# A change to a kernel

A Trainium2 kernel in raw Bass. Each change is traced through the code before it is run; then its result is given, and at the end why.

## The reference

~~~python
import numpy as np
import jax
import jax.numpy as jnp
def _softmax(x, axis=-1):
    return jax.nn.softmax(x, axis=axis)
def _gelu(x):
    return jax.nn.gelu(x, approximate=True)
def _silu(x):
    return jax.nn.silu(x)
def _sigmoid(x):
    return jax.nn.sigmoid(x)
def _layernorm(x, axis=-1, eps=1e-05):
    m = jnp.mean(x, axis=axis, keepdims=True)
    v = jnp.var(x, axis=axis, keepdims=True)
    return (x - m) / jnp.sqrt(v + eps)
def _scatter_add(tgt, idx, src, axis=0):
    return tgt.at[idx].add(src)
def _segment_sum(src, seg, n):
    return jax.ops.segment_sum(src, seg, n)
kernel_name = 'mk_adj_resnorm_d1_adj_r2_442dab'
def setup_inputs(seed: int=0):
    np.random.seed(seed)
    _w = jnp.asarray
    def _rec_inputs():
        import jax
        import jax.numpy as jnp
        _gk = jax.random.key(seed)
        x = -9.806e-05 + 1 * jax.random.normal(jax.random.fold_in(_gk, 1), (4096, 128), jnp.float32)
        _a = jax.random.bernoulli(jax.random.fold_in(_gk, 2), 0.000976562, (4096, 4096))
        _a = jnp.logical_or(_a, jnp.swapaxes(_a, -1, -2))
        _a = jnp.logical_or(_a, jnp.eye(4096, dtype=bool))
        adj = _a.astype(jnp.int32)
        return (x, adj)
    x, adj = _rec_inputs()
    def _L0_gnn_setup():
        import jax, jax.numpy as jnp
        import numpy as np
        NEG_INF = -9000000000000000.0
        LEAKY_SLOPE = 0.2
        key = jax.random.key(seed)
        k1, k2, k3, k4 = jax.random.split(key, 4)
        N, dim = (2048, 128)
        hidden = jax.random.normal(k1, (N, dim), dtype=jnp.float32)
        adj = jax.random.randint(k2, (N, N), 0, 5)
        W = jax.random.normal(k3, (4, dim), dtype=jnp.float32) * (1.0 / np.sqrt(dim))
        b = jax.random.normal(k4, (4,), dtype=jnp.float32) * 0.01
        return {'hidden': hidden, 'adj': adj, 'W': W, 'b': b}
    _L0_gnn_all = _L0_gnn_setup()
    _L0_gnn_in = {k: v for k, v in _L0_gnn_all.items() if k in ('W', 'b')}
    del _L0_gnn_all
    return {'x': x, 'adj': adj, 'L0_gnn_W': _L0_gnn_in['W'], 'L0_gnn_b': _L0_gnn_in['b']}
def reference(x, adj, L0_gnn_W, L0_gnn_b):
    import jax
    import jax.numpy as jnp
    def _L0_gnn_ref(hidden, adj, W, b):
        import jax, jax.numpy as jnp
        import numpy as np
        NEG_INF = -9000000000000000.0
        LEAKY_SLOPE = 0.2
        hw = hidden[None, :, :] * W[:, None, :]
        e = jnp.einsum('knd,md->knm', hw, hidden) + b[:, None, None]
        e = jax.nn.leaky_relu(e, negative_slope=LEAKY_SLOPE)
        neg = jnp.asarray(NEG_INF, dtype=e.dtype)
        alpha = jnp.where(adj == 1, e[0], neg)
        alpha = jnp.where(adj == 2, e[1], alpha)
        alpha = jnp.where(adj == 3, e[2], alpha)
        alpha = jnp.where(adj == 4, e[3], alpha)
        alpha = jax.nn.softmax(alpha, axis=-1)
        return alpha @ hidden
    x = _layernorm(x + _L0_gnn_ref(x, adj, L0_gnn_W, L0_gnn_b), axis=-1)
    return x
_drawn_inputs = setup_inputs
def setup_inputs(seed=0):
    import zlib
    import numpy as np
    out = dict(_drawn_inputs(seed))
    spreads = {}
    factors = {'L0_gnn_b': 50.318}
    for name, (base, spread) in spreads.items():
        noise = np.random.default_rng([zlib.crc32(name.encode()), seed]).standard_normal(out[name].shape)
        drawn = base * np.exp(spread * noise) if base else spread * noise
        out[name] = jnp.asarray(drawn.astype(out[name].dtype))
    for name, factor in factors.items():
        out[name] = (out[name] * factor).astype(out[name].dtype)
    return out
~~~

## The kernel

This version passes the check below. Parts that the changes do not touch are left out, as marked.

~~~python
import concourse.bass as bass
from concourse import mybir
from contextlib import ExitStack
P = 128
BANK = 512
SLOPE = 0.2
EPS = 1e-5
NEG = -9000000000000000.0
BIG = 2.0 ** 63
X_SCALE = 16.0
XW_SCALE = 64.0
PROB_SCALE = 4096.0
SCORE_SCALE = X_SCALE * XW_SCALE
KINK = 1.0 / SLOPE - 1.0
TINY_SUM = 1e-30
FLAG_SCORE = 1e15
FLAG_PART = 32768.0
UNITS = 8
def graph_attention(nc, x_d, adj_d, w_d, b_d, out_d):
    f32, f16, bf16, i32 = mybir.dt.float32, mybir.dt.float16, mybir.dt.bfloat16, mybir.dt.int32
    ALU, ACT, AX = mybir.AluOpType, mybir.ActivationFunctionType, mybir.AxisListType
    N, D = x_d.shape
    HEADS = w_d.shape[0]
    TILES = N // P
    PAIRS = TILES // 2
    HALF = 2 * BANK
    QUARTERS = N // HALF
# ... lines 28 to 30 left out
    adj_tiles = adj_d.rearrange("(t p) m -> p t m", p=P)
    out_tiles = out_d.rearrange("(t p) d -> p t d", p=P)
    ctx = ExitStack()
    with ctx:
        def sb(name, shape, dt):
            return ctx.enter_context(nc.sbuf_tensor(name, shape, dt))
        def ps(name, shape, dt):
            return ctx.enter_context(nc.psum_tensor(name, shape, dt))
        def sem(name):
            return ctx.enter_context(nc.semaphore(name))
# ... lines 41 to 43 left out
        xT_hi = sb("xT_hi", [P, N], f16)
        xT_lo = sb("xT_lo", [P, N], f16)
        xwT_hi = sb("xwT_hi", [P, N], f16)
        xwT_lo = sb("xwT_lo", [P, N], f16)
        adj = sb("adj", [P, 2, N], i32)
        mask = sb("mask", [P, 2, N], bf16)
        relu = sb("relu", [P, 2, HALF], f32)
        probs = sb("probs", [P, 2, N], f32)
# ... lines 52 to 57 stand in the diff
        relu_bias = sb("relu_bias", [P, 1], f32)
        kink_bias = sb("kink_bias", [P, 1], f32)
        chunk_max = sb("chunk_max", [P, 2, QUARTERS], f32)
        row_max = sb("row_max", [P, TILES], f32)
        max_part = sb("max_part", [P, 2], f32)
        max_kink = sb("max_kink", [P, 2], f32)
        shift = sb("shift", [P, 2], f32)
# ... lines 65 to 71 left out
        var_eps = sb("var_eps", [P, 2], f32)
        rstd = sb("rstd", [P, 2], f32)
        offset = sb("offset", [P, 2], f32)
# ... lines 75 to 84 stand in the diff
        work_ps = ps("work_ps", [P, 4, BANK], f32)
        trans_ps = work_ps[:, 0:3, :]
        mixed_ps = work_ps[:, 3, :]
        x_loaded = [sem(f"x_loaded{c}") for c in range(QUARTERS)]
        w_loaded = sem("w_loaded")
# ... lines 90 to 95 stand in the diff
        xT_hi_ready = sem("xT_hi_ready")
        xT_split = sem("xT_split")
        xwT_hi_begun = sem("xwT_hi_begun")
        xwT_begun = sem("xwT_begun")
# ... lines 100 to 106 stand in the diff
        mask_ready = sem("mask_ready")
        scores_ready = sem("scores_ready")
        masked_ready = sem("masked_ready")
        relu_ready = sem("relu_ready")
        leaky_ready = sem("leaky_ready")
        last_leaky_ready = sem("last_leaky_ready")
        max_kept = sem("max_kept")
        max_part_ready = sem("max_part_ready")
        max_kink_ready = sem("max_kink_ready")
        shift_ready = sem("shift_ready")
# ... lines 117 to 129 left out
        offset_ready = sem("offset_ready")
        norm_ready = sem("norm_ready")
# ... lines 132 to 138 stand in the diff
        g_adj = sem("g_adj")
        g_xw = sem("g_xw")
# ... lines 141 to 150 left out
        g_norm = sem("g_norm")
        g_stored = sem("g_stored")
# ... lines 153 to 158 stand in the diff
            return isinstance(tile, int) and tile < n
        def over_pairs(eng, pair, peeled, drained=2):
            for j in range(peeled):
                pair(j)
            with eng.Fori(peeled, PAIRS) as j:
                pair(j)
            for j in range(PAIRS, PAIRS + drained):
                pair(j)
        def set_up_ps(c):
            return work_ps[:, 2 * (c % 2):2 * (c % 2) + 2, :].rearrange("p a b -> p (a b)")
# ... lines 169 to 174 stand in the diff
        LAST_LEAKY_LAG = 11
        T_LAG = 13
        HI_LAG = T_LAG
        LO_LAG = T_LAG + 1
# ... lines 179 to 186 stand in the diff
        def _(sp):
            n = TILES // QUARTERS
# ... lines 189 to 197 stand in the diff
                    i = 2 * j + s
                    if exists(i) and not first(i, 2):
                        sp.wait_ge(mask_ready, QUARTERS * i - QUARTERS)
                        sp.dma_start(adj[:, s, :], adj_tiles[:, bass.ds(i, 1), :]).then_inc(adj_loaded[s], 16)
                    k = i - STORE_LAG
                    if exists(k):
                        store(k, 1 - s)
            def store(k, s):
                sp.wait_ge(norm_ready, k + 1)
                sp.dma_start(out_tiles[:, bass.ds(k, 1), :], normed[:, s, :]).then_inc(stored[s], 16)
            over_pairs(sp, pair, peeled=3, drained=3)
            for s in range(2):
                sp.wait_ge(stored[s], 16 * PAIRS)
            sp.wait_ge(flag_ready, 1)
            general = sp.value_load(flag_word[0:1, 0:1], min_val=0, max_val=1)
            with sp.If(general > 0):
                with sp.Fori(0, TILES) as t:
                    sp.dma_start(adj[:, 0, :], adj_tiles[:, bass.ds(t, 1), :]).then_inc(g_adj, 16)
                    sp.wait_ge(g_norm, t + 1)
                    sp.dma_start(out_tiles[:, bass.ds(t, 1), :], normed[:, 0, :]).then_inc(g_stored, 16)
                sp.wait_ge(g_stored, 16 * TILES)
            sp.nop()
        @block.gpsimd
        def _(pool):
            nc.gpsimd.memset(ident[:, :], 0.0).then_inc(cleared, 1)
            nc.gpsimd.memset(minus_half[:, :], -0.5).then_inc(cleared, 1)
            nc.gpsimd.memset(xparts[:, :, 2 * D:2 * D + 1], X_SCALE).then_inc(ones_ready, 1)
# ... lines 225 to 235 stand in the diff
                settled(pool)
                nc.gpsimd.tensor_scalar(mask[:, s, cols], adj[:, s, cols], -1.0, BIG,
                                        ALU.add, ALU.mult).then_inc(mask_ready, 1)
            def leaky(i, s, c):
                part = probs[:, s, HALF * c:HALF * c + HALF]
                pool.wait_ge(relu_ready, QUARTERS * i + c + 1)
                nc.gpsimd.tensor_tensor(part, part, relu[:, c % 2, :], ALU.add).then_inc(leaky_ready, 1)
            def deviation(i, s):
                pool.wait_ge(var_ready, i + 1)
                settled(pool)
                nc.gpsimd.tensor_scalar(var_eps[:, s:s + 1], mean_var[:, s, 1:2], EPS, None,
                                        ALU.add).then_inc(eps_added, 1)
                pool.wait_ge(eps_added, i + 1)
                nc.gpsimd.tensor_tensor(rstd[:, s:s + 1], var_eps[:, s:s + 1], minus_half[:, :],
# ... lines 250 to 281 stand in the diff
            with pool.If(general > 0):
                for s in range(2):
                    pool.wait_ge(stored[s], 16 * PAIRS)
                with pool.Fori(0, TILES) as t:
                    pool.wait_ge(g_var, t + 1)
                    settled(pool)
                    nc.gpsimd.tensor_scalar(var_eps[:, 0:1], mean_var[:, 0, 1:2], EPS, None,
                                            ALU.add).then_inc(g_pool, 1)
# ... lines 290 to 299 left out
        def _(pe):
            def make_xT(c):
                pe.wait_ge(x_loaded[c], 16)
                if c >= 2:
                    pe.wait_ge(xT_split, c - 1)
                if c == 2:
                    pe.wait_ge(xwT_split, 1)
                elif c == 3:
                    pe.wait_ge(xwT_kept, 1)
                for k in range(HALF // P):
                    last = nc.tensor.transpose(set_up_ps(c)[:, P * k:P * k + P], x[:, HALF // P * c + k, :],
                                               ident[:, :])
                last.then_inc(xT_ready, 1)
# ... lines 313 to 317 left out
            def scores(j, r):
                off, u = back(r, 0)
# ... lines 320 to 329 left out
                if h == 0 and not (isinstance(i, int) and QUARTERS * i + c < 2):
                    pe.wait_ge(masked_ready, QUARTERS * i + c - 1)
                out = score_ps[:, c % 2, h * BANK:h * BANK + BANK]
                cols = slice(u * BANK, u * BANK + BANK)
# ... lines 334 to 341 stand in the diff
                    pe.wait_ge(xwT_hi_begun, 1)
                if c >= 2:
                    pe.wait_ge(masked_ready, c - 1)
                halves = [(score_ps[:, c % 2, h * BANK:h * BANK + BANK],
                           slice(HALF * c + BANK * h, HALF * c + BANK * h + BANK)) for h in range(2)]
                for out, cols in halves:
                    nc.tensor.matmul(out, xwT_hi[:, 0:P], xT_hi[:, cols], start=True, stop=False)
                if c == 0:
                    pe.wait_ge(xwT_begun, 1)
                for out, cols in halves:
# ... lines 352 to 367 stand in the diff
                    pe.wait_ge(low_ready, UNITS * i + g - (2 if g >= 3 else 4 if g == 2 else 1))
                for k in range(BLOCKS):
                    m = g * BANK + k * P
                    last = nc.tensor.transpose(trans_ps[:, g % 3, P * k:P * k + P], probs[:, off % 2, m:m + P],
# ... lines 372 to 378 stand in the diff
                if g == 1:
                    if not first(i):
# ... lines 381 to 383 left out
            def mix_unit(i, g):
# ... lines 385 to 389 left out
                for k in range(BLOCKS):
# ... lines 391 to 395 left out
                    last = nc.tensor.matmul(mixed_ps[:, D:2 * D + 1], lo, xparts[:, m, D:2 * D + 1], start=False,
                                            stop=(m == TILES - 1), skip_group_check=True)
                last.then_inc(mixed, 1)
            def pair(j):
                for r in range(2 * UNITS):
# ... lines 401 to 410 stand in the diff
            general = pe.value_load(flag_word[0:1, 0:1], min_val=0, max_val=1)
            with pe.If(general > 0):
                for c in range(QUARTERS):
# ... lines 414 to 419 left out
                pe.wait_ge(g_xT, QUARTERS)
# ... lines 421 to 444 left out
        def _(act):
# ... lines 446 to 451 left out
            def xT_high(c):
                act.wait_ge(xT_ready, c + 1)
                nc.scalar.activation(xT_hi[:, HALF * c:HALF * c + HALF], set_up_ps(c), ACT.Copy,
                                     scale=X_SCALE).then_inc(xT_hi_ready, 1)
            def keep_xwT(c):
                act.wait_ge(xT_split, c + 1)
                nc.scalar.activation(xwT_scaled[:, HALF * c:HALF * c + HALF], set_up_ps(c), ACT.Copy,
                                     scale=w_scaled[:, :]).then_inc(xwT_kept, 1)
            def xwT_high(c):
                if c == 0:
                    act.wait_ge(xwT_begun, 1)
                    nc.scalar.activation(xwT_hi[:, P:HALF], set_up_ps(0)[:, P:HALF], ACT.Copy,
                                         scale=w_scaled[:, :]).then_inc(xwT_hi_ready, 1)
                else:
                    cols = slice(HALF * c, HALF * c + HALF)
                    act.wait_ge(xwT_kept, c)
                    nc.scalar.activation(xwT_hi[:, cols], xwT_scaled[:, cols], ACT.Copy).then_inc(xwT_hi_ready, 1)
            def x_high(c):
                rows = slice(TILES // QUARTERS * c, TILES // QUARTERS * (c + 1))
                act.wait_ge(x_loaded[c], 16)
                nc.scalar.activation(xparts[:, rows, D:2 * D], x[:, rows, :], ACT.Copy, scale=X_SCALE)\
                    .then_inc(xparts_hi, 1)
            x_high(0)
            xT_high(0)
# ... lines 476 to 501 stand in the diff
                off, u = back(r, EXP_LAG)
                i = 2 * j + off
                if u % 2 or not exists(i):
                    return
# ... lines 506 to 520 stand in the diff
                act.wait_ge(transposed, UNITS * i + g + 1)
                if not (isinstance(i, int) and UNITS * i + g < 4):
                    act.wait_ge(mixed, UNITS * i + g - 3)
                nc.scalar.activation(probT_hi[:, g % 4, :], trans_ps[:, g % 3, :], ACT.Copy,
                                     scale=PROB_SCALE).then_inc(high_ready, 1)
            def do_norm(j, r):
                off, u = back(r, NORM_LAG)
# ... lines 528 to 534 left out
                nc.scalar.activation(normed[:, s, :], y[:, s, :], ACT.Identity, bias=offset[:, s:s + 1],
                                     scale=rstd[:, s:s + 1]).then_inc(norm_ready, 1)
            def pair(j):
                for r in range(2 * UNITS):
                    do_high(j, r)
# ... lines 540 to 552 stand in the diff
            act.wait_ge(flag_ready, 1)
            general = act.value_load(flag_word[0:1, 0:1], min_val=0, max_val=1)
            with act.If(general > 0):
                for c in range(QUARTERS):
# ... lines 557 to 559 left out
                with act.Fori(0, TILES) as t:
                    act.wait_ge(g_alpha, t + 1)
                    nc.scalar.activation(probs[:, 0, :], probs[:, 0, :], ACT.Exp, bias=shift[:, 0:1],
                                         accum_out=part_sum[:, 0:1]).then_inc(g_probs, 1)
# ... lines 564 to 570 left out
        def _(dve):
            dve.wait_ge(w_loaded, 16)
            nc.vector.tensor_scalar(w_scaled[:, :], w_col[:, 0:1], SLOPE * XW_SCALE, None, ALU.mult).then_inc(bias_ready, 1)
            dve.wait_ge(bias_ready, 1)
            def split_xT(c):
                cols = slice(HALF * c, HALF * c + HALF)
                dve.wait_ge(xT_hi_ready, c + 1)
                nc.vector.scalar_tensor_tensor(out=xT_lo[:, cols], in0=set_up_ps(c), scalar=X_SCALE,
                                               in1=xT_hi[:, cols], op0=ALU.mult, op1=ALU.subtract)\
                    .then_inc(xT_split, 1)
            def split_xwT(c):
                dve.wait_ge(xwT_hi_ready, c + 1)
                if c == 0:
                    nc.vector.scalar_tensor_tensor(out=xwT_lo[:, P:HALF], in0=set_up_ps(0)[:, P:HALF],
                                                   scalar=w_scaled[:, :], in1=xwT_hi[:, P:HALF],
                                                   op0=ALU.mult, op1=ALU.subtract).then_inc(xwT_split, 1)
                else:
# ... lines 588 to 619 stand in the diff
                dve.wait_ge(high_ready, UNITS * i + g + 1)
                if not (isinstance(i, int) and UNITS * i + g < 4):
                    dve.wait_ge(mixed, UNITS * i + g - 3)
# ... lines 623 to 632 stand in the diff
                dve.wait_ge(mask_ready, q + 1)
                if not first(i, 2):
                    dve.wait_ge(transposed, UNITS * i - 2 * UNITS + 2 * c + 2)
                dve.wait_ge(scores_ready, 2 * q + 2)
                if c:
                    dve.wait_ge(masked_ready, q)
                elif not first(i, 2):
                    dve.wait_ge(max_kept, i - 1)
                settled(dve)
                nc.vector.tensor_tensor_reduce(
                    out=probs[:, s, HALF * c:HALF * c + HALF], in0=score_ps[:, c % 2, :],
                    in1=mask[:, s, HALF * c:HALF * c + HALF],
                    scale=1.0, scalar=chunk_max[:, s, c - 1:c] if c else -3e38, op0=ALU.add, op1=ALU.max,
                    accum_out=chunk_max[:, s, c:c + 1]).then_inc(masked_ready, 1)
# ... lines 647 to 653 stand in the diff
                nc.vector.tensor_tensor(part, part, relu[:, 1, :], ALU.add).then_inc(last_leaky_ready, 1)
# ... lines 655 to 675 stand in the diff
                off, u = back(r, (MIX_LAG + 8, MIX_LAG + 8, MIX_LAG + 8, MIX_LAG + 9, MIX_LAG + 10, OFFSET_LAG)[step])
                i = 2 * j + off
                if u or not exists(i):
                    return
                s = off % 2
# ... lines 681 to 683 left out
                elif step == 1:
                    dve.wait_ge(inv_ready, i + 1)
                    nc.vector.scalar_tensor_tensor(out=y_hi[:, s, :], in0=mixed_ps[:, D:2 * D],
                                                   scalar=inv_sum[:, s:s + 1],
                                                   in1=x[:, bass.ds(i, 1), :].rearrange("p a d -> p (a d)"),
                                                   op0=ALU.mult, op1=ALU.add).then_inc(y_hi_ready, 1)
                elif step == 2:
# ... lines 691 to 693 left out
                    nc.vector.scalar_tensor_tensor(out=y[:, s, :], in0=mixed_ps[:, 0:D],
                                                   scalar=inv_sum[:, s:s + 1], in1=y_hi[:, s, :],
                                                   op0=ALU.mult, op1=ALU.add).then_inc(y_ready, 1)
# ... lines 697 to 699 left out
                elif step == 4:
                    dve.wait_ge(stats_ready, i + 1)
                    settled(dve)
                    nc.vector.bn_aggr(mean_var[:, s, :], stats[:, s, :]).then_inc(var_ready, 1)
                else:
# ... lines 705 to 732 stand in the diff
                    do_low(j, r)
                    do_tail(j, r, 1)
                    do_tail(j, r, 2)
                    do_tail(j, r, 3)
# ... lines 737 to 755 stand in the diff
            with dve.If(general > 0):
                dve.wait_ge(norm_ready, TILES)
                STEPS = HEADS + UNITS * (3 + 3 * HEADS) + 4
                with dve.Fori(0, TILES) as t:
# ... lines 760 to 765 left out
                    dve.wait_ge(g_xT, QUARTERS)
# ... lines 767 to 772 left out
                    for u in range(UNITS):
                        cols = slice(u * BANK, u * BANK + BANK)
# ... lines 775 to 822 left out
~~~

## The check

Each version is built for the chip and then run in the instruction-level simulator with its race detector on. The run must end, and the outputs must be finite and agree with the reference within bounds. A version can fail by a data race, a semaphore race, a deadlock, NaN or inf, wrong values, a read of memory that it has not written, or a refusal by the build. The simulator fills memory that was never written with NaN and refuses most reads of bytes that still belong to an earlier tile.

## Change 1, to the kernel above

~~~diff
--- before.py
+++ after.py
@@ -52,6 +52,7 @@
         probT_hi = sb("probT_hi", [P, 4, BANK], f16)
         probT_lo = sb("probT_lo", [P, 4, BANK], f16)
         ident = sb("ident", [P, P], f32)
+        ident_mask = sb("ident_mask", [P, P], bf16)
         w_col = sb("w_col", [P, HEADS], f32)
         b_all = sb("b_all", [P, HEADS], f32)
         w_scaled = sb("w_scaled", [P, 1], f32)
@@ -75,10 +76,13 @@
         warm = sb("warm", [P, 1], f32)
         minus_half = sb("minus_half", [P, 1], f32)
         normed = sb("normed", [P, 2, D], f32)
-        flag_parts = sb("flag_parts", [P, QUARTERS + 1], f32)
-        flag_scaled = sb("flag_scaled", [P, 2 * QUARTERS + 1], f32)
+        flag_parts = sb("flag_parts", [P, QUARTERS], f32)
+        flag_scaled = sb("flag_scaled", [P, 2 * QUARTERS], f32)
+        flag_range = sb("flag_range", [P, 1], f32)
+        flag_score = sb("flag_score", [P, 1], f32)
+        flag_both = sb("flag_both", [P, 1], f32)
         w_limit = sb("w_limit", [P, 2], f32)
-        flag_row = sb("flag_row", [P, 1], f32)
+        flag_wide = sb("flag_wide", [P, P], f32)
         flag_max = sb("flag_max", [P, 1], f32)
         flag_word = sb("flag_word", [P, 1], i32)
         score_ps = ps("score_ps", [P, 2, HALF], f32)
@@ -90,6 +94,7 @@
         b_loaded = sem("b_loaded")
         cleared = sem("cleared")
         ident_ready = sem("ident_ready")
+        ident_mask_ready = sem("ident_mask_ready")
         xparts_hi = sem("xparts_hi")
         xparts_ready = sem("xparts_ready")
         xT_ready = sem("xT_ready")
@@ -100,7 +105,7 @@
         xwT_kept = sem("xwT_kept")
         xwT_hi_ready = sem("xwT_hi_ready")
         xwT_split = sem("xwT_split")
-        adj_begun = sem("adj_begun")
+        adj_begun = [sem(f"adj_begun{s}") for s in range(2)]
         bias_ready = sem("bias_ready")
         passed = sem("passed")
         adj_loaded = [sem(f"adj_loaded{s}") for s in range(2)]
@@ -132,7 +137,9 @@
         stored = [sem(f"stored{s}") for s in range(2)]
         flag_step = sem("flag_step")
         flag_local = sem("flag_local")
-        flag_step_pool = sem("flag_step_pool")
+        flag_cleared = sem("flag_cleared")
+        flag_turned = sem("flag_turned")
+        flag_found = sem("flag_found")
         flag_ready = sem("flag_ready")
         g_transposed = sem("g_transposed")
         g_xT = sem("g_xT")
@@ -153,6 +160,14 @@
         block = ctx.enter_context(nc.Block())
         def back(r, lag):
             return (r - lag) // UNITS, (r - lag) % UNITS
+        def back_t(j, r, lag):
+            off, u = back(r, lag - 2)
+            i = 2 * j + off
+            if first(i) and exists(i):
+                return off, u
+            off, u = back(r, lag)
+            i = 2 * j + off
+            return (off, u) if not (first(i) and exists(i)) else (-2 * TILES, u)
         def exists(tile):
             return not isinstance(tile, int) or 0 <= tile < TILES
         def first(tile, n=1):
@@ -169,6 +184,9 @@
         def settled(eng):
             eng.sem_inc(passed, 1)
         WARM_UP = 10
+        HEAD = 2
+        HEAD_RELU_LAG = 2
+        HEAD_MASKED_LAG = 3
         MASKED_LAG = 2
         RELU_LAG = 3
         EXP_LAG = 10
@@ -179,8 +197,10 @@
         MIX_LAG = T_LAG + 2
         OFFSET_LAG = MIX_LAG + 16
         NORM_LAG = OFFSET_LAG
-        X_HIGH_AT = (11, 13)
-        X_LOW_AT = (11, 12, 14, 15)
+        X_HIGH_AT = (13, 15)
+        X_LOW_AT = (14, 15)
+        X_RANGE_AT = (3, 9, 13)
+        FLAGS_AT = (4, 5, 6, 10, 11)
         XWT_HIGH_AT = (1, 5, 9)
         XWT_LOW_AT = (7, 11, 15)
         @block.sync
@@ -189,9 +209,10 @@
             for c in range(QUARTERS):
                 sp.dma_start(x[:, n * c:n * c + n, :], x_rows[:, n * c:n * c + n, :]).then_inc(x_loaded[c], 16)
                 if c == 1:
-                    sp.dma_start(adj[:, 0, 0:N // 2], adj_tiles[:, 0, 0:N // 2]).then_inc(adj_begun, 16)
+                    sp.dma_start(adj[:, 0, 0:N // 2], adj_tiles[:, 0, 0:N // 2]).then_inc(adj_begun[0], 16)
             sp.dma_start(adj[:, 0, N // 2:N], adj_tiles[:, 0, N // 2:N]).then_inc(adj_loaded[0], 16)
-            sp.dma_start(adj[:, 1, :], adj_tiles[:, 1, :]).then_inc(adj_loaded[1], 16)
+            sp.dma_start(adj[:, 1, 0:N // 2], adj_tiles[:, 1, 0:N // 2]).then_inc(adj_begun[1], 16)
+            sp.dma_start(adj[:, 1, N // 2:N], adj_tiles[:, 1, N // 2:N]).then_inc(adj_loaded[1], 16)
             STORE_LAG = 5
             def pair(j):
                 for s in range(2):
@@ -225,11 +246,14 @@
             pool.wait_ge(cleared, 2)
             nc.gpsimd.affine_select(out=ident[:, :], in_=ident[:, :], compare_op=ALU.not_equal, fill=1.0, base=0,
                                     pattern=[[-1, P]], channel_multiplier=1).then_inc(ident_ready, 1)
+            pool.wait_ge(ident_ready, 1)
+            nc.gpsimd.tensor_copy(ident_mask[:, :], ident[:, :]).then_inc(ident_mask_ready, 1)
+            nc.gpsimd.memset(flag_wide[:, :], 0.0).then_inc(flag_cleared, 1)
             def make_mask(i, s, c):
                 cols = slice(HALF * c, HALF * c + HALF)
-                if first(i) and c < 2:
-                    pool.wait_ge(adj_begun, 16)
-                elif c == 0 or first(i):
+                if first(i, 2) and c < 2:
+                    pool.wait_ge(adj_begun[s], 16)
+                elif c == 0 or first(i, 2):
                     pool.wait_ge(adj_loaded[s], 8 * (i - s) + 16)
                 if not first(i, 2):
                     pool.wait_ge(masked_ready, QUARTERS * i - 2 * QUARTERS + c + 1)
@@ -250,32 +274,32 @@
                                         ALU.pow).then_inc(rstd_ready, 1)
             for c in range(QUARTERS):
                 make_mask(0, 0, c)
+            def keep_max(i, s):
+                pool.wait_ge(masked_ready, QUARTERS * i + QUARTERS)
+                settled(pool)
+                nc.gpsimd.tensor_copy(row_max[:, bass.ds(i, 1)],
+                                      chunk_max[:, s, QUARTERS - 1:QUARTERS]).then_inc(max_kept, 1)
             def pair(j):
                 for s in range(2):
                     i = 2 * j + s
                     for c in range(QUARTERS):
-                        if exists(i) and c < QUARTERS - 1:
-                            leaky(i, s, c)
-                        elif exists(i):
-                            pool.wait_ge(masked_ready, QUARTERS * i + QUARTERS)
-                            settled(pool)
-                            nc.gpsimd.tensor_copy(row_max[:, bass.ds(i, 1)],
-                                                  chunk_max[:, s, QUARTERS - 1:QUARTERS]).then_inc(max_kept, 1)
+                        if exists(i) and not first(i, HEAD):
+                            if c < QUARTERS - 1:
+                                leaky(i, s, c)
+                            else:
+                                keep_max(i, s)
                         if c == 1 and exists(i - 3):
                             deviation(i - 3, 1 - s)
                         if exists(i + 1):
                             make_mask(i + 1, 1 - s, c)
+                    if first(i, HEAD):
+                        keep_max(i, s)
             for j in range(3):
                 pair(j)
             with pool.Fori(3, PAIRS - 1) as j:
                 pair(j)
             for j in range(PAIRS - 1, PAIRS + 1):
                 pair(j)
-            pool.wait_ge(flag_local, 1)
-            nc.gpsimd.partition_all_reduce(flag_max[:, :], flag_row[:, :], P,
-                                           bass.bass_isa.ReduceOp.max).then_inc(flag_step_pool, 1)
-            pool.wait_ge(flag_step_pool, 1)
-            nc.gpsimd.tensor_scalar(flag_word[:, :], flag_max[:, :], 1.0, None, ALU.is_gt).then_inc(flag_ready, 1)
             deviation(TILES - 1, 1)
             pool.wait_ge(flag_ready, 1)
             general = pool.value_load(flag_word[0:1, 0:1], min_val=0, max_val=1)
@@ -334,8 +358,15 @@
                 rows = bass.ds(P * i, P)
                 nc.tensor.matmul(out, xwT_hi[:, rows], xT_hi[:, cols], start=True, stop=False)
                 nc.tensor.matmul(out, xwT_hi[:, rows], xT_lo[:, cols], start=False, stop=False)
-                nc.tensor.matmul(out, xwT_lo[:, rows], xT_hi[:, cols], start=False, stop=True)\
-                    .then_inc(scores_ready, 1)
+                if first(i, HEAD):
+                    nc.tensor.matmul(out, xwT_lo[:, rows], xT_hi[:, cols], start=False, stop=False)
+                    if h == 0:
+                        pe.wait_ge(mask_ready, QUARTERS * i + c + 1)
+                    nc.tensor.matmul(out, ident_mask[:, :], mask[:, off % 2, cols], start=False, stop=True)\
+                        .then_inc(scores_ready, 1)
+                else:
+                    nc.tensor.matmul(out, xwT_lo[:, rows], xT_hi[:, cols], start=False, stop=True)\
+                        .then_inc(scores_ready, 1)
             def first_scores(c):
                 pe.wait_ge(xT_hi_ready, c + 1)
                 if c == 0:
@@ -352,16 +383,21 @@
                     nc.tensor.matmul(out, xwT_lo[:, 0:P], xT_hi[:, cols], start=False, stop=False)
                 pe.wait_ge(xT_split, c + 1)
                 for out, cols in halves:
-                    nc.tensor.matmul(out, xwT_hi[:, 0:P], xT_lo[:, cols], start=False, stop=True)\
+                    nc.tensor.matmul(out, xwT_hi[:, 0:P], xT_lo[:, cols], start=False, stop=False)
+                if c == 0:
+                    pe.wait_ge(ident_mask_ready, 1)
+                pe.wait_ge(mask_ready, c + 1)
+                for out, cols in halves:
+                    nc.tensor.matmul(out, ident_mask[:, :], mask[:, 0, cols], start=False, stop=True)\
                         .then_inc(scores_ready, 1)
             def transposes(j, r):
-                off, g = back(r, T_LAG)
+                off, g = back_t(j, r, T_LAG)
                 i = 2 * j + off
                 if not exists(i):
                     return
-                if g == 0 and first(i):
-                    pe.wait_ge(xT_split, QUARTERS)
-                    pe.wait_ge(xwT_kept, QUARTERS - 1)
+                if first(i) and g in (0, 2):
+                    pe.wait_ge(xT_split, 3 + g // 2)
+                    pe.wait_ge(xwT_kept, 2 + g // 2)
                 if g % 2 == 0:
                     pe.wait_ge(probs_ready, QUARTERS * i + g // 2 + 1)
                 if g >= 3 or not first(i):
@@ -372,7 +408,7 @@
                                                ident[:, :])
                 last.then_inc(transposed, 1)
             def mix(j, r):
-                off, g = back(r, MIX_LAG)
+                off, g = back_t(j, r, MIX_LAG)
                 i = 2 * j + off
                 if not exists(i) or g == 0:
                     return
@@ -401,10 +437,13 @@
                     if isinstance(j, int) and j == 2 and r == 0:
                         pe.wait_ge(xwT_split, QUARTERS)
                     scores(j, r)
-                    if isinstance(j, int) and j == 0 and r == 3:
-                        make_xT(2)
-                        make_xT(3)
+                    if isinstance(j, int) and j == 0 and r in (1, 3):
+                        make_xT(2 + r // 2)
                     transposes(j, r)
+                    if isinstance(j, int) and j == PAIRS and r == 8:
+                        pe.wait_ge(flag_cleared, 1)
+                        pe.wait_ge(flag_local, 1)
+                        nc.tensor.transpose(score_ps[:, 0, 0:P], flag_wide[:, :], ident[:, :]).then_inc(flag_turned, 1)
                     mix(j, r)
             over_pairs(pe, pair, peeled=2)
             pe.wait_ge(flag_ready, 1)
@@ -476,26 +515,39 @@
             act.wait_ge(bias_ready, 1)
             nc.scalar.activation(xwT_hi[:, 0:P], set_up_ps(0)[:, 0:P], ACT.Copy, scale=w_scaled[:, :])\
                 .then_inc(xwT_hi_begun, 1)
+            x_high(1)
+            xwT_high(0)
             xT_high(1)
-            xwT_high(0)
             keep_xwT(1)
-            x_high(1)
+            def do_head_relu(j, r):
+                off, u = back(r, HEAD_RELU_LAG)
+                i = 2 * j + off
+                if u % 2 or not first(i, HEAD) or not exists(i):
+                    return
+                c = u // 2
+                q = QUARTERS * i + c
+                if q == 0:
+                    act.wait_ge(bias_ready, 3)
+                act.wait_ge(scores_ready, 2 * q + 2)
+                if q >= 2:
+                    act.wait_ge(masked_ready, q - 1)
+                nc.scalar.activation(relu[:, c % 2, :], score_ps[:, c % 2, :], ACT.Relu,
+                                     bias=relu_bias[:, :], scale=KINK).then_inc(relu_ready, 1)
             def do_relu(j, r):
                 off, u = back(r, RELU_LAG)
                 i = 2 * j + off
-                if u % 2 or not exists(i):
+                if u % 2 or first(i, HEAD) or not exists(i):
                     return
                 q = QUARTERS * i + u // 2
                 c = u // 2
-                if first(i) and c == 0:
-                    act.wait_ge(bias_ready, 3)
                 act.wait_ge(masked_ready, q + 1)
                 if c >= 2:
-                    act.wait_ge(leaky_ready, (QUARTERS - 1) * i + c - 1)
-                elif c == 1 and not first(i):
-                    act.wait_ge(last_leaky_ready, i)
-                elif not first(i):
-                    act.wait_ge(leaky_ready, (QUARTERS - 1) * i)
+                    act.wait_ge(leaky_ready, (QUARTERS - 1) * (i - HEAD) + c - 1)
+                elif not first(i, HEAD + 1):
+                    if c == 1:
+                        act.wait_ge(last_leaky_ready, i - HEAD)
+                    else:
+                        act.wait_ge(leaky_ready, (QUARTERS - 1) * (i - HEAD))
                 nc.scalar.activation(relu[:, c % 2, :], probs[:, off % 2, HALF * c:HALF * c + HALF], ACT.Relu,
                                      bias=relu_bias[:, :], scale=KINK).then_inc(relu_ready, 1)
             def do_exp(j, r):
@@ -506,15 +558,17 @@
                 s, c = off % 2, u // 2
                 if c == 0:
                     act.wait_ge(shift_ready, i + 1)
-                if c < QUARTERS - 1:
-                    act.wait_ge(leaky_ready, (QUARTERS - 1) * i + c + 1)
+                if first(i, HEAD):
+                    act.wait_ge(masked_ready, QUARTERS * i + c + 1)
+                elif c < QUARTERS - 1:
+                    act.wait_ge(leaky_ready, (QUARTERS - 1) * (i - HEAD) + c + 1)
                 else:
-                    act.wait_ge(last_leaky_ready, i + 1)
+                    act.wait_ge(last_leaky_ready, i - HEAD + 1)
                 part = probs[:, s, HALF * c:HALF * c + HALF]
                 nc.scalar.activation(part, part, ACT.Exp, bias=shift[:, s:s + 1],
                                      scale=1.0 / SCORE_SCALE).then_inc(probs_ready, 1)
             def do_high(j, r):
-                off, g = back(r, HI_LAG)
+                off, g = back_t(j, r, HI_LAG)
                 i = 2 * j + off
                 if not exists(i):
                     return
@@ -540,13 +594,14 @@
                     do_relu(j, r)
                     do_exp(j, r)
                     do_norm(j, r)
-                    if isinstance(j, int) and j == 0 and r in (5, 7):
-                        keep_xwT(r // 2)
+                    if isinstance(j, int) and j == 0 and r == 9:
+                        keep_xwT(2)
+                        keep_xwT(3)
+                    do_head_relu(j, r)
                     if isinstance(j, int) and j == 1 and r in XWT_HIGH_AT:
                         xwT_high(1 + XWT_HIGH_AT.index(r))
-                    if isinstance(j, int) and j == 0 and r == 3:
-                        xT_high(2)
-                        xT_high(3)
+                    if isinstance(j, int) and j == 0 and r in (3, 5):
+                        xT_high(2 + r // 4)
                     if isinstance(j, int) and j == 0 and r in X_HIGH_AT:
                         x_high(2 + X_HIGH_AT.index(r))
             over_pairs(act, pair, peeled=2)
@@ -588,32 +643,34 @@
                     cols = slice(HALF * c, HALF * c + HALF)
                     nc.vector.tensor_tensor(xwT_lo[:, cols], xwT_scaled[:, cols], xwT_hi[:, cols],
                                             ALU.subtract).then_inc(xwT_split, 1)
-            dve.wait_ge(xwT_hi_begun, 1)
-            split_xT(0)
-            nc.vector.scalar_tensor_tensor(out=xwT_lo[:, 0:P], in0=set_up_ps(0)[:, 0:P], scalar=w_scaled[:, :],
-                                           in1=xwT_hi[:, 0:P], op0=ALU.mult, op1=ALU.subtract)\
-                .then_inc(xwT_begun, 1)
-            split_xT(1)
             def do_x_low(c):
                 rows = slice(TILES // QUARTERS * c, TILES // QUARTERS * (c + 1))
                 dve.wait_ge(xparts_hi, c + 1)
                 nc.vector.scalar_tensor_tensor(out=xparts[:, rows, 0:D], in0=x[:, rows, :], scalar=X_SCALE,
                                                in1=xparts[:, rows, D:2 * D], op0=ALU.mult, op1=ALU.subtract)\
                     .then_inc(xparts_ready, 1)
-            def do_set_up(r):
-                if r == 1:
-                    dve.wait_ge(b_loaded, 16)
-                    nc.vector.tensor_scalar(kink_bias[:, :], b_all[:, 0:1], -KINK * SLOPE, None,
-                                            ALU.mult).then_inc(bias_ready, 1)
-                    nc.vector.tensor_scalar(relu_bias[:, :], b_all[:, 0:1], KINK * SLOPE * SCORE_SCALE, None,
-                                            ALU.mult).then_inc(bias_ready, 1)
-                elif r == 3:
-                    split_xwT(0)
-                elif r == 4:
-                    split_xT(2)
-                    split_xT(3)
+            def do_range_flag(c):
+                dve.wait_ge(x_loaded[c], 16)
+                rows = slice(TILES // QUARTERS * c, TILES // QUARTERS * (c + 1))
+                nc.vector.tensor_reduce(flag_parts[:, c:c + 1], x[:, rows, :].rearrange("p a d -> p (a d)"), AX.X, ALU.max,
+                                        apply_absolute_value=True).then_inc(flag_step, 1)
+            do_range_flag(0)
+            do_x_low(0)
+            dve.wait_ge(xwT_hi_begun, 1)
+            split_xT(0)
+            nc.vector.scalar_tensor_tensor(out=xwT_lo[:, 0:P], in0=set_up_ps(0)[:, 0:P], scalar=w_scaled[:, :],
+                                           in1=xwT_hi[:, 0:P], op0=ALU.mult, op1=ALU.subtract)\
+                .then_inc(xwT_begun, 1)
+            dve.wait_ge(b_loaded, 16)
+            nc.vector.tensor_scalar(kink_bias[:, :], b_all[:, 0:1], -KINK * SLOPE, None,
+                                    ALU.mult).then_inc(bias_ready, 1)
+            nc.vector.tensor_scalar(relu_bias[:, :], b_all[:, 0:1], KINK * SLOPE * SCORE_SCALE, None,
+                                    ALU.mult).then_inc(bias_ready, 1)
+            do_x_low(1)
+            split_xwT(0)
+            split_xT(1)
             def do_low(j, r):
-                off, g = back(r, LO_LAG)
+                off, g = back_t(j, r, LO_LAG)
                 i = 2 * j + off
                 if not exists(i):
                     return
@@ -623,10 +680,33 @@
                 nc.vector.scalar_tensor_tensor(out=probT_lo[:, g % 4, :], in0=trans_ps[:, g % 3, :], scalar=PROB_SCALE,
                                                in1=probT_hi[:, g % 4, :], op0=ALU.mult, op1=ALU.subtract)\
                     .then_inc(low_ready, 1)
+            def do_head_masked(j, r):
+                off, u = back(r, HEAD_MASKED_LAG)
+                i = 2 * j + off
+                if u % 2 or not first(i, HEAD) or not exists(i):
+                    return
+                c, s = u // 2, off % 2
+                q = QUARTERS * i + c
+                dve.wait_ge(relu_ready, q + 1)
+                if c:
+                    dve.wait_ge(masked_ready, q)
+                nc.vector.tensor_tensor_reduce(
+                    out=probs[:, s, HALF * c:HALF * c + HALF], in0=score_ps[:, c % 2, :], in1=relu[:, c % 2, :],
+                    scale=1.0, scalar=chunk_max[:, s, c - 1:c] if c else -3e38, op0=ALU.add, op1=ALU.max,
+                    accum_out=chunk_max[:, s, c:c + 1]).then_inc(masked_ready, 1)
+            def do_head_max(j, r):
+                off, u = back(r, HEAD_MASKED_LAG + 6)
+                i = 2 * j + off
+                if u or not first(i, HEAD) or not exists(i):
+                    return
+                s = off % 2
+                dve.wait_ge(masked_ready, QUARTERS * i + QUARTERS)
+                nc.vector.tensor_scalar(shift[:, s:s + 1], chunk_max[:, s, QUARTERS - 1:QUARTERS], -1.0 / SCORE_SCALE,
+                                        None, ALU.mult).then_inc(shift_ready, 1)
             def do_masked(j, r):
                 off, u = back(r, MASKED_LAG)
                 i = 2 * j + off
-                if u % 2 or not exists(i):
+                if u % 2 or first(i, HEAD) or not exists(i):
                     return
                 c, s = u // 2, off % 2
                 q = QUARTERS * i + c
@@ -647,7 +727,7 @@
             def do_last_leaky(j, r):
                 off, u = back(r, LAST_LEAKY_LAG)
                 i = 2 * j + off
-                if u or not exists(i):
+                if u or first(i, HEAD) or not exists(i):
                     return
                 dve.wait_ge(relu_ready, QUARTERS * i + QUARTERS)
                 part = probs[:, off % 2, N - HALF:N]
@@ -655,21 +735,21 @@
             def do_max(j, r, step):
                 off, u = back(r, MASKED_LAG + (6, 7)[step])
                 i = 2 * j + off
-                if u or not exists(i):
+                if u or first(i, HEAD) or not exists(i):
                     return
                 s = off % 2
                 m = chunk_max[:, s, QUARTERS - 1:QUARTERS]
                 if step == 0:
                     dve.wait_ge(masked_ready, QUARTERS * i + QUARTERS)
-                    if first(i):
+                    if first(i, HEAD + 1):
                         dve.wait_ge(bias_ready, 3)
                     nc.vector.tensor_scalar(max_part[:, s:s + 1], m, -1.0 / SCORE_SCALE, None,
                                             ALU.mult).then_inc(max_part_ready, 1)
                     nc.vector.tensor_scalar(max_kink[:, s:s + 1], m, -KINK / SCORE_SCALE, kink_bias[:, :],
                                             ALU.mult, ALU.add).then_inc(max_kink_ready, 1)
                 else:
-                    dve.wait_ge(max_part_ready, i + 1)
-                    dve.wait_ge(max_kink_ready, i + 1)
+                    dve.wait_ge(max_part_ready, i - HEAD + 1)
+                    dve.wait_ge(max_kink_ready, i - HEAD + 1)
                     nc.vector.tensor_scalar(shift[:, s:s + 1], max_kink[:, s:s + 1], 0.0, max_part[:, s:s + 1],
                                             ALU.min, ALU.add).then_inc(shift_ready, 1)
             def do_tail(j, r, step):
@@ -705,28 +785,42 @@
                     dve.wait_ge(rstd_ready, i + 1)
                     nc.vector.tensor_scalar(offset[:, s:s + 1], mean_var[:, s, 0:1], rstd[:, s:s + 1], -1.0,
                                             ALU.mult, ALU.mult).then_inc(offset_ready, 1)
-            def do_range_flag(c):
-                nc.vector.tensor_reduce(flag_parts[:, c:c + 1], xT_hi[:, HALF * c:HALF * c + HALF], AX.X, ALU.max,
-                                        apply_absolute_value=True).then_inc(flag_step, 1)
-            def do_flags():
+            def do_range_flags():
                 n = QUARTERS
-                dve.wait_ge(max_kept, TILES)
-                nc.vector.tensor_reduce(flag_parts[:, n:n + 1], row_max[:, :], AX.X, ALU.max,
-                                        apply_absolute_value=True).then_inc(flag_step, 1)
-                nc.vector.tensor_scalar(w_limit[:, 0:1], w_scaled[:, :], 1.0 / (X_SCALE * FLAG_PART), None,
+                nc.vector.tensor_scalar(w_limit[:, 0:1], w_scaled[:, :], 1.0 / FLAG_PART, None,
                                         ALU.mult).then_inc(flag_step, 1)
-                dve.wait_ge(flag_step, n + 2)
+                dve.wait_ge(flag_step, n + 1)
                 nc.vector.tensor_scalar(w_limit[:, 1:2], w_limit[:, 0:1], -1.0, w_limit[:, 0:1],
                                         ALU.mult, ALU.max).then_inc(flag_step, 1)
-                nc.vector.tensor_scalar(flag_scaled[:, 0:n], flag_parts[:, 0:n], 1.0 / FLAG_PART, None,
+                nc.vector.tensor_scalar(flag_scaled[:, 0:n], flag_parts[:, 0:n], X_SCALE / FLAG_PART, None,
                                         ALU.mult).then_inc(flag_step, 1)
-                nc.vector.tensor_scalar(flag_scaled[:, 2 * n:2 * n + 1], flag_parts[:, n:n + 1], 1.0 / FLAG_SCORE,
-                                        None, ALU.mult).then_inc(flag_step, 1)
-                dve.wait_ge(flag_step, n + 5)
+                dve.wait_ge(flag_step, n + 3)
                 nc.vector.tensor_scalar(flag_scaled[:, n:2 * n], flag_parts[:, 0:n], w_limit[:, 1:2], None,
                                         ALU.mult).then_inc(flag_step, 1)
-                dve.wait_ge(flag_step, n + 6)
-                nc.vector.tensor_reduce(flag_row[:, :], flag_scaled[:, :], AX.X, ALU.max).then_inc(flag_local, 1)
+                dve.wait_ge(flag_step, n + 4)
+                nc.vector.tensor_reduce(flag_range[:, :], flag_scaled[:, :], AX.X, ALU.max).then_inc(flag_step, 1)
+            def do_flags(step):
+                n = QUARTERS + 5
+                if step == 0:
+                    dve.wait_ge(max_kept, TILES)
+                    nc.vector.tensor_reduce(flag_score[:, :], row_max[:, :], AX.X, ALU.max,
+                                            apply_absolute_value=True).then_inc(flag_step, 1)
+                elif step == 1:
+                    dve.wait_ge(flag_step, n + 1)
+                    nc.vector.tensor_scalar(flag_both[:, :], flag_score[:, :], 1.0 / FLAG_SCORE, flag_range[:, :],
+                                            ALU.mult, ALU.max).then_inc(flag_step, 1)
+                elif step == 2:
+                    dve.wait_ge(flag_cleared, 1)
+                    dve.wait_ge(flag_step, n + 2)
+                    nc.vector.tensor_scalar(flag_wide[:, 0:1], flag_both[:, :], 2.0, None,
+                                            ALU.min).then_inc(flag_local, 1)
+                elif step == 3:
+                    dve.wait_ge(flag_turned, 1)
+                    nc.vector.tensor_reduce(flag_max[:, :], score_ps[:, 0, 0:P], AX.X, ALU.max).then_inc(flag_found, 1)
+                else:
+                    dve.wait_ge(flag_found, 1)
+                    nc.vector.tensor_scalar(flag_word[:, :], flag_max[:, :], 1.0, None,
+                                            ALU.is_gt).then_inc(flag_ready, 1)
             def pair(j):
                 for r in range(2 * UNITS):
                     do_tail(j, r, 0)
@@ -737,19 +831,23 @@
                     do_tail(j, r, 4)
                     do_tail(j, r, 5)
                     do_masked(j, r)
+                    do_head_masked(j, r)
                     do_max(j, r, 1)
                     do_last_leaky(j, r)
-                    if isinstance(j, int) and j == 0:
-                        do_set_up(r)
+                    if isinstance(j, int) and j == 0 and r in (4, 6):
+                        split_xT(r // 2)
                     if isinstance(j, int) and j == 0 and r in X_LOW_AT:
-                        do_x_low(X_LOW_AT.index(r))
+                        do_x_low(2 + X_LOW_AT.index(r))
                     if isinstance(j, int) and j == 1 and r in XWT_LOW_AT:
                         split_xwT(1 + XWT_LOW_AT.index(r))
-                    if isinstance(j, int) and j == PAIRS and r in (0, 2, 4, 6):
-                        do_range_flag(r // 2)
-                    if isinstance(j, int) and j == PAIRS and r == 9:
-                        do_flags()
+                    if isinstance(j, int) and j == 1 and r in X_RANGE_AT:
+                        do_range_flag(1 + X_RANGE_AT.index(r))
+                    if isinstance(j, int) and j == 1 and r == 15:
+                        do_range_flags()
+                    if isinstance(j, int) and j == PAIRS and r in FLAGS_AT:
+                        do_flags(FLAGS_AT.index(r))
                     do_max(j, r, 0)
+                    do_head_max(j, r)
             over_pairs(dve, pair, peeled=2)
             dve.wait_ge(flag_ready, 1)
             general = dve.value_load(flag_word[0:1, 0:1], min_val=0, max_val=1)
~~~

### Trace

1. Hunks in order.
- New SBUF: `ident_mask` bf16, `flag_wide` [P,P] f32 and small flag columns; `flag_row` goes.
- New semaphores: `ident_mask_ready`, `adj_begun[0..1]`, `flag_cleared`, `flag_turned`, `flag_found`; `flag_step_pool` goes.
- `back_t` moves tile 0's transposes, high, low and mix two steps earlier. HEAD = 2 gives tiles 0 and 1 another path.
- SP: tile 1's adjacency comes in two halves.
- Pool: `ident_mask`, the `flag_wide` memset, no `leaky` for head tiles, `keep_max` after the masks, all-reduce removed.
- PE: identity matmul adds the mask in `score_ps` for head tiles; `make_xT(2)` and `(3)` at r = 1, 3; staged waits for bank reuse; flag transpose at j = PAIRS, r = 8.
- ACT: `do_head_relu`, counts less HEAD, set-up moved.
- DVE: `do_head_masked`, `do_head_max`, counts less HEAD, range flags from `x`, flags in five steps.

2. `back_t`, with R = 16j + r. T_LAG = 13: tile 0 g = 0 at R = 11, g = 7 at R = 18. At R = 19, lag 11 gives tile 1, so the fall-through uses lag 13, which gives tile 0 g = 6; that is replaced by off = -64, and `exists` is false. Tile 1 begins at R = 21. In j = 2 and later the smallest tile at lags 13 to 15 is 2j-2 = 2, so the symbolic loop never needs the tile-0 form. No unit is doubled or lost.

3. Adjacency. `make_mask(1,1,c)` waits `adj_begun[1]` 16 for c < 2 and `adj_loaded[1]` 8*(1-1)+16 = 16 for c = 2, 3. Tile 2 waits `adj_loaded[0]` 32, tile 3 `adj_loaded[1]` 32: half load plus one full load each. The reload of tile 3 waits `mask_ready` 8, so no two loads on one semaphore overlap a wait. Closed.

4. Mask on the PE. `ident_mask` is copied after `ident_ready`; the PE waits `ident_mask_ready` in `first_scores(0)`. Mask chunk c of tile 0 waits `mask_ready` c+1, tile 1 waits 4+c+1 at h = 0, which covers h = 1. Both operands are bf16 in SBUF; each output is one bank of 512 fp32, and only the first matmul of the group has start. Zero times -2^63 adds only a zero, so values are exact for adj = 1 and about -2^63 for adj = 0. Is the mask overwritten early? Tile 2's `make_mask` waits `masked_ready` c+1, which follows `relu_ready`, which follows `scores_ready` 2q+2, incremented by the mask-reading matmuls. Closed.

5. Head arithmetic. relu = Relu(4s + bias), probs = s + relu, so `chunk_max` is already the maximum of the leaky scores and shift = -max/SCORE_SCALE. The ordinary path gives -m/S + min(-4m/S - kink, 0), the same value. Masked entries have relu 0 and exp 0. The diagonal is 1, so each row has a live entry. One PSUM input only in the reduce.

6. Head buffers. `relu[:, c%2]` for q waits `masked_ready` q-1, the reader at q-2. The PE rewrites a score pair after `masked_ready` 4i+c-1, again q-2 finished, and DVE's read follows ACT's. Thus ACT on pair q%2 and DVE on q-1 touch different banks. The Trainium skill's PSUM page counts read against read as a collision; none arises here.

7. Handover at tile 2. ACT relu c = 0 waits `masked_ready` 9, c = 1 waits 10, beyond the last head readers q = 6, 7. c = 2 waits `leaky_ready` 1. Tile 3: c = 0 waits 3, c = 1 waits `last_leaky_ready` 1. Exp of tile 2 waits 1, 2, 3 and last 1. `max_part_ready` i-HEAD+1 is 1. Pool's `relu_ready` counts keep 4i because the head increments it. `max_kept` for tile 2 c = 0 is 1, incremented by `keep_max(0)`. All agree.

8. Set-up banks. Chunks 0 and 2 use work banks 0, 1; chunks 1 and 3 use 2, 3. `make_xT(2)` waits `xT_split` 1 and `xwT_split` 1; `make_xT(3)` waits `xT_split` 2 and `xwT_kept` 1: all readers. Transposes g = 0, 1 write banks 0, 1 after `xT_split` 3 and `xwT_kept` 2; g = 2 writes bank 2 after 4 and 3. Mix writes bank 3 first at R = 14, behind the R = 13 waits. In the preamble ACT's chunk-0 read waits `xwT_begun`, and DVE's `split_xwT(0)` waits `xwT_hi_ready`. `keep_xwT` waits for the split. No shared bank is read at once.

9. Cycle over R = 0..9? ACT R=3 `xT_high(2)` needs PE R=1, which needs DVE's preamble `split_xwT(0)`, which needs ACT's preamble. DVE R=4 needs ACT R=3. PE R=4 needs `masked_ready` 1 (DVE R=3) and `xT_split` 3 (DVE R=4). ACT R=6 needs PE R=4. PE R=6 needs `xT_split` 4 (DVE R=6), which needs ACT R=5. ACT R=8, DVE R=9 then shift; exp at R=10. Acyclic.

10. Cycle over R = 10..18? DVE R=15 `do_x_low(3)` needs ACT R=15 `x_high(3)`, behind `do_high` g = 4, which needs PE transposes R=15 and `mixed` 1 from PE R=14. If mix needs `xparts_ready` only for its own rows, unit 0 needs 1, made in the preamble; unit 4 near R=17 needs 3 (DVE R=14). If the left-out lines waited for all four at unit 0, this would be a cycle. The deciding lines of `mix_unit` are left out. The per-chunk `xparts_ready` increments fit the staged form. PE R=16 waits `masked_ready` 7, made at DVE R=15. Tile 1's `shift` is at R=17, exp at R=18.

11. Pool order: masks 0, masks 1, `keep_max(0)` (masked 4), masks 2, `keep_max(1)` (masked 8). Tile 1's scores need masks 5..8, already issued before the wait. No cycle.

12. Flags. `flag_step`: four ranges, then 5, wait 5; 6, 7, wait 7; 8, wait 8; 9. `do_flags` n = 9: 10, wait 10; 11, wait 11. Range parts 1 to 3 run at j = 1, r = 3, 9, 13, and `do_range_flags` at r = 15. The flag now pairs a row's |x| with the feature's w on the same partition, a changed heuristic; with |x| near 5 and small w everything is far below 1, so the flag stays 0.

13. Flag transpose. `flag_wide` is memset, column 0 written after `flag_cleared`, then transposed: partition 0 of `score_ps[:, 0, 0:P]` holds all 128 values, and `flag_word[0:1]` reads there. PE at R=264 waits `flag_local` (DVE R=262), after `max_kept` 32; Pool reaches that after `masked_ready` 128 (R=256) and `deviation(28)` (R=249). DVE R=266 waits `flag_turned`. No cycle; the last score read precedes `flag_local`. Outstanding drained stages need only earlier steps.

14. Space grows under 1 KiB per partition. Printed large buffers plus x, xparts and xwT_scaled come to about 184 KiB against about 208 KiB usable.

15. Forecast: a pass. The riskiest new access is ACT and DVE both reading `score_ps`, closed by `dve.wait_ge(relu_ready, q + 1)`. The residual risk is a cycle through the unseen `xparts_ready` wait of step 10.

Verdict before the run: it passes the check (chance of passing: 80 in 100).

### Result

The version passed the check. It also gave the right result on a Trainium2 chip.

## Why change 1 passed

A near version failed with a semaphore race:

~~~text
SemaphoreRace: Pool (I-180) waits for semaphore $119 adj_begun >= 16, which can be met by SP (I-54) (incremented it to 16) and also by SP (I-58) (incremented it to 32): on hardware the wait may pass after either.
~~~

From that version to this one:

~~~diff
--- before.py
+++ after.py
@@ -106,5 +106,5 @@
         xwT_hi_ready = sem("xwT_hi_ready")
         xwT_split = sem("xwT_split")
-        adj_begun = sem("adj_begun")
+        adj_begun = [sem(f"adj_begun{s}") for s in range(2)]
         bias_ready = sem("bias_ready")
         passed = sem("passed")
@@ -210,7 +210,7 @@
                 sp.dma_start(x[:, n * c:n * c + n, :], x_rows[:, n * c:n * c + n, :]).then_inc(x_loaded[c], 16)
                 if c == 1:
-                    sp.dma_start(adj[:, 0, 0:N // 2], adj_tiles[:, 0, 0:N // 2]).then_inc(adj_begun, 16)
+                    sp.dma_start(adj[:, 0, 0:N // 2], adj_tiles[:, 0, 0:N // 2]).then_inc(adj_begun[0], 16)
             sp.dma_start(adj[:, 0, N // 2:N], adj_tiles[:, 0, N // 2:N]).then_inc(adj_loaded[0], 16)
-            sp.dma_start(adj[:, 1, 0:N // 2], adj_tiles[:, 1, 0:N // 2]).then_inc(adj_begun, 16)
+            sp.dma_start(adj[:, 1, 0:N // 2], adj_tiles[:, 1, 0:N // 2]).then_inc(adj_begun[1], 16)
             sp.dma_start(adj[:, 1, N // 2:N], adj_tiles[:, 1, N // 2:N]).then_inc(adj_loaded[1], 16)
             STORE_LAG = 5
@@ -253,5 +253,5 @@
                 cols = slice(HALF * c, HALF * c + HALF)
                 if first(i, 2) and c < 2:
-                    pool.wait_ge(adj_begun, 16 * i + 16)
+                    pool.wait_ge(adj_begun[s], 16)
                 elif c == 0 or first(i, 2):
                     pool.wait_ge(adj_loaded[s], 8 * (i - s) + 16)
~~~

The easiest place to break is the split of tile 1's adjacency load. SP issues the first half of tile 0 and the first half of tile 1 with no wait on the first between them, and Pool starts on whichever its wait admits. The passing code has `adj_begun = [sem(f"adj_begun{s}") for s in range(2)]` and `pool.wait_ge(adj_begun[s], 16)`, so only one load can bring each semaphore to 16.

The near version put both loads on one `adj_begun` and waited for `16 * i + 16`. For tile 0 that is 16. The message names Pool (I-180) waiting for 16, which SP (I-54) meets, raising it to 16, and which SP (I-58), raising it to 32, can also meet. The deciding rule comes from the message, and the Trainium skill's DMA page gives the mechanism: a DMA's 16 is made of separate engine completions, so with two DMAs in flight on one semaphore the second's completions can fill the count before the first has landed. Tile 0's mask could then be made from adjacency not yet landed. Stale data there was not run.

The second halves use `adj_loaded[s]`, already one per slot. Their reloads wait `mask_ready` at `QUARTERS * i - QUARTERS`: 4 for tile 2, 8 for tile 3. The masks counted there already waited for the slot's earlier loads, so those loads never overlap.

The trace in hindsight. The forecast was right. Step 3 decided it: it gives tile 1 its own wait, `adj_begun[1]` 16, gets 32 for tiles 2 and 3, and finds that no two loads on one semaphore overlap a wait. It does not say that one shared semaphore would have raced; step 15 ranks the `score_ps` reads first instead.

Step 14 is false: "about 184 KiB". The printed large buffers make 128 KiB; x adds 16, xparts about 16 and xwT_scaled 16 if f32, which is about 176.

Step 10 rested on the left-out lines of `mix_unit` and guessed a staged `xparts_ready` wait. The passing run shows that no such cycle arises, and settles that doubt, though not the form of the wait. Step 14 used shapes of x, xparts and xwT_scaled that are not printed.

To carry over. When a load is split or a second DMA is added while an earlier one may be in flight, check that each wait's semaphore can reach its count only by the DMA it is meant for. Raising the count per tile on one shared semaphore does not give that unless each later increment is ordered after the wait, or after the increments that the wait counts.
